# A change to a kernel

A Trainium2 kernel in Tile for eight cores. Each change is traced through the code before it is run; then its result is given, and at the end why.

## The inputs

From the reference program:

~~~python
kernel_name = 'mk_seq_postln_d1_jaxref_r4_f91004'
_drawn_inputs = setup_float32
def setup_float32(seed: int=0):
    np.random.seed(seed)
    _w = jnp.asarray
    def _L0_attn_setup():
        import jax, jax.numpy as jnp
        import numpy as np
        B_SZ, L, D, N, R = (2, 512, 512, 128, 128)
        key = jax.random.key(0)
        ks = jax.random.split(key, 8)
        s = lambda k, shape: jax.random.normal(k, shape, jnp.float32) * 0.02
        return {'x': jax.random.normal(ks[0], (B_SZ, L, D), jnp.float32), 'norm_w': jnp.ones((D,), jnp.float32), 'select_proj_w': s(ks[1], (D, D)), 'select_proj_b': jnp.zeros((D,), jnp.float32), 'select_gate': jnp.ones((D,), jnp.float32), 'x_proj_w': s(ks[2], (R + 2 * N, D)), 'dt_proj_w': s(ks[3], (D, R)), 'dt_proj_b': jnp.zeros((D,), jnp.float32), 'A_log': s(ks[4], (D, N)), 'D_param': jnp.ones((D,), jnp.float32), 'out_proj_w': s(ks[5], (D, D))}
    _L0_attn_in = _L0_attn_setup()
    def _L0_ffn_setup():
        import jax, jax.numpy as jnp
        import numpy as np
        DIM_IN = 512
        DIM_HIDDEN = 2048
        key = jax.random.key(0)
        k_x, k_g, k_u, k_d = jax.random.split(key, 4)
        s_in = 1.0 / np.sqrt(DIM_IN)
        s_hid = 1.0 / np.sqrt(DIM_HIDDEN)
        x = jax.random.normal(k_x, (4, 512, DIM_IN), dtype=jnp.float32)
        w_gate = jax.random.uniform(k_g, (DIM_HIDDEN, DIM_IN), jnp.float32, -s_in, s_in)
        w_up = jax.random.uniform(k_u, (DIM_HIDDEN, DIM_IN), jnp.float32, -s_in, s_in)
        w_down = jax.random.uniform(k_d, (DIM_IN, DIM_HIDDEN), jnp.float32, -s_hid, s_hid)
        return {'x': x, 'w_gate': w_gate, 'w_up': w_up, 'w_down': w_down}
    _L0_ffn_in = _L0_ffn_setup()
    _d = {'L0_attn_x': _L0_attn_in['x'], 'L0_attn_norm_w': _L0_attn_in['norm_w'], 'L0_attn_select_proj_w': _L0_attn_in['select_proj_w'], 'L0_attn_select_proj_b': _L0_attn_in['select_proj_b'], 'L0_attn_select_gate': _L0_attn_in['select_gate'], 'L0_attn_x_proj_w': _L0_attn_in['x_proj_w'], 'L0_attn_dt_proj_w': _L0_attn_in['dt_proj_w'], 'L0_attn_dt_proj_b': _L0_attn_in['dt_proj_b'], 'L0_attn_A_log': _L0_attn_in['A_log'], 'L0_attn_D_param': _L0_attn_in['D_param'], 'L0_attn_out_proj_w': _L0_attn_in['out_proj_w'], 'L0_ffn_w_gate': _L0_ffn_in['w_gate'], 'L0_ffn_w_up': _L0_ffn_in['w_up'], 'L0_ffn_w_down': _L0_ffn_in['w_down']}
    _x0 = _d['L0_attn_x']
    _d['L0_attn_x'] = jax.random.normal(jax.random.fold_in(jax.random.key(0), 1), (2, 1024, 512), dtype=_x0.dtype)
    del _x0
    return _d
def setup_float32(seed=0):
    import zlib
    import numpy as np
    out = dict(_drawn_inputs(seed))
    spreads = {'L0_attn_norm_w': (1.0, 0.2),
     'L0_attn_select_proj_b': (0.0, 0.8),
     'L0_attn_select_gate': (1.0, 0.6),
     'L0_attn_dt_proj_b': (0.0, 0.8),
     'L0_attn_D_param': (1.0, 0.2)}
    factors = {'L0_attn_dt_proj_w': 8.0, 'L0_attn_A_log': 38.692}
    for name, (base, spread) in spreads.items():
        noise = np.random.default_rng([zlib.crc32(name.encode()), seed]).standard_normal(out[name].shape)
        drawn = base * np.exp(spread * noise) if base else spread * noise
        out[name] = jnp.asarray(drawn.astype(out[name].dtype))
    for name, factor in factors.items():
        out[name] = (out[name] * factor).astype(out[name].dtype)
    return out
def setup_inputs():
    return {k: jnp.asarray(v).astype(jnp.bfloat16) for k, v in setup_float32(0).items()}
~~~

## The kernel

This version passes the check below.

~~~python
import concourse.bass as bass
from concourse import mybir
from concourse.kernels.custom_comms.mesh import tile_mesh_allgather_device, tile_mesh_alltoall_device
AF = mybir.ActivationFunctionType
ALU = mybir.AluOpType
F32 = mybir.dt.float32
BF = mybir.dt.bfloat16
PSUM = bass.MemoryType.PSUM
DRAM = bass.MemoryType.DRAM
L = 1024
NCH = 16
GROUP = [list(range(8))]
def input_shard_spec():
    q = ("core_b", "hbm")
    return {
        "L0_attn_dt_proj_w": (q, None),
        "L0_attn_dt_proj_b": (q,),
        "L0_attn_A_log": (q, None),
        "L0_attn_D_param": (q,),
    }
def kernel(tc, ins, outs):
    nc = tc.nc
    out = outs[0]
    M, A = ALU.mult, ALU.add
    x = ins["L0_attn_x"]
    pid = nc.partition_id()
    b = pid // 4
    q = pid % 4
    sg = dict(skip_group_check=True)
    from contextlib import ExitStack
    with ExitStack() as es:
        E = es.enter_context
        P1 = E(tc.tile_pool(name="persist", bufs=1))
        chp = E(tc.tile_pool(name="chain", bufs=3, space=PSUM))
        exp_ = E(tc.tile_pool(name="ex", bufs=3, space=PSUM))
        ffp = E(tc.tile_pool(name="ff", bufs=1, space=PSUM))
        yp = E(tc.tile_pool(name="yp", bufs=1, space=PSUM))
        dp = E(tc.tile_pool(name="dscr", bufs=1, space=DRAM))
        def ch_tile(dt=F32):
            return chp.tile([128, 512], F32, name="ch", tag="ch") if dt == F32 else chp.tile([128, 1024], BF, name="chb", tag="ch")
        ident = P1.tile([128, 128], BF, name="ident")
        ones = P1.tile([128, 128], BF, name="ones")
        zer = P1.tile([128, 128], BF, name="zer")
        AM = P1.tile([128, 32, 128], BF, name="AM")
        dtm = P1.tile([128, 2, L], BF, name="dtm")
        dt2 = P1.tile([128, 4, 2, 32], BF, name="dt2")
        Cb = P1.tile([128, L], BF, name="Cb")
        ybase = P1.tile([128, L], BF, name="ybase")
        wgT = P1.tile([128, 4, 2048], BF, name="wgT")
        wuT = P1.tile([128, 4, 2048], BF, name="wuT")
        wdT = P1.tile([128, 16, 512], BF, name="wdT")
        woT = P1.tile([128, 4, 512], BF, name="woT")
        BT = P1.tile([128, 2, 8, 128], BF, name="BT")
        uT = P1.tile([128, 8, 128], BF, name="uT")
        eps6 = P1.tile([128, 1], F32, name="eps6")
        mhalf = P1.tile([64, 1], F32, name="mhalf")
        uD = [dp.tile([128, 32, 128], BF, name=f"uD{i}") for i in range(3)]
        ap_ = E(tc.tile_pool(name="ap", bufs=4))
        pap = E(tc.tile_pool(name="pap", bufs=2))
        winp = E(tc.tile_pool(name="win", bufs=2))
        wp = E(tc.tile_pool(name="wp", bufs=5))
        vmp = E(tc.tile_pool(name="vmp", bufs=2))
        hp = E(tc.tile_pool(name="hp", bufs=3))
        a_t, pa_t, U_t, ysb_t = {}, {}, {}, {}
        def load_u(tb):
            v = uD[tb % 3][0:32, :, :]
            for ul in range(4):
                r0 = 64 * (ul % 2) + 32 * (ul // 2)
                v = uD[tb % 3][r0:r0 + 32, :, :]
                nc.sync.dma_start(out=bass.AP(v.tensor, v.offset, [[32 * 128 + 128, 32], [1, 128]]), in_=uT[32 * ul:32 * ul + 32, tb, :])
            U = winp.tile([128, 32, 128], BF, name="U", tag="U")
            nc.sync.dma_start(out=U[:], in_=uD[tb % 3][:, :, :])
            U_t[tb] = U
        def e_bank(kind, c, h, rg, early=False):
            hr = slice(64 * h, 64 * h + 64)
            ex = ch_tile() if early else exp_.tile([128, 512], F32, name="ex", tag="ex")
            if kind == "a":
                R = 4
                rhs = dtm[hr, :, c * 64:(c + 1) * 64]
                dst = a_t[c][:]
            else:
                R = 8
                rhs = dt2[hr, c]
                dst = pa_t[c][:]
            exv = ex[:].rearrange("p (r s t) -> p r s t", r=R, s=2)
            dv = dst[:, :, 64 * h:64 * h + 64].rearrange("p t (s r) -> p r s t", s=2)[:, R * rg:R * rg + R]
            mm = [lambda r=r: nc.tensor.matmul(exv[:, r], AM[hr, R * rg + r, :], rhs, start=True, stop=True, **sg) for r in range(R)]
            return mm, lambda: nc.scalar.activation(dv, exv, AF.Exp)
        esched = {}
        for c in range(NCH):
            for rg in range(8):
                esched.setdefault(max(8 * c - 9 + rg, -1), []).append([("a", c, h, rg) for h in range(2)])
        for cc in range(4):
            for k in range(8):
                esched.setdefault(max(k - 2, -1) if cc == 0 else 32 * cc - 22 + 4 * k, []).append([("p", cc, k % 2, k // 2)])
        def e_step(s):
            for n, banks in enumerate(esched.get(s, ())):
                if s < 0:
                    yield
                for kind, c, h, rg in banks:
                    if kind == "a" and c not in a_t:
                        a_t[c] = ap_.tile([128, 64, 128], BF, name="a", tag="a")
                    if kind == "p" and c not in pa_t:
                        pa_t[c] = pap.tile([128, 32, 128], BF, name="pa", tag="pa")
                bs = [e_bank(*bk, early=s < 0 and n % 2 == 1) for bk in banks]
                for r in range(len(bs[0][0])):
                    for mm, _ in bs:
                        mm[r]()
                for _, ac in bs:
                    ac()
        es.enter_context(tc.manual_schedule(engines={mybir.EngineType.PE, mybir.EngineType.DVE, mybir.EngineType.Activation, mybir.EngineType.Pool, mybir.EngineType.SP}))
        pre_pool = tc.tile_pool(name="pre", bufs=1)
        pre = pre_pool.__enter__()
        xTo = pre.tile([128, L], BF, name="xTo")
        wsn = wdT[:, 8:12, :]
        wxn = wdT[:, 12:15, :]
        wdn = pre.tile([128, 128], BF, name="wdn")
        wsT = woT
        wxT = pre.tile([128, 4, 384], BF, name="wxT")
        wdtT = pre.tile([128, 128], BF, name="wdtT")
        wgf = wgT[:].rearrange("p k d -> p (k d)")
        xnt = wgf[:, 0:4096].rearrange("p (t d) -> p t d", t=8)
        xtk = wgf[:, 4096:8192].rearrange("p (t d) -> p t d", t=8)
        xnr = wuT[:, :, 0:L]
        xm = wuT[:, :, L:2 * L]
        zt = wdT[:, 0:8, :]
        HS = [slice(0, 512), slice(512, 1024)]
        nw = pre.tile([128, 4], BF, name="nw")
        sb = pre.tile([128, 4], BF, name="sb")
        sgt = pre.tile([128, 4], BF, name="sgt")
        nwo = pre.tile([128, 1], BF, name="nwo")
        dpb = pre.tile([128, 1], BF, name="dpb")
        Dp = pre.tile([128, 1], BF, name="Dp")
        al = pre.tile([128, 128], BF, name="al")
        nc.sync.dma_start(out=xtk[:, 0:4, :], in_=x[bass.ds(b, 1), 0:512, :].rearrange("o (t p) d -> p (o t) d", p=128))
        nc.scalar.dma_start(out=wsn, in_=ins["L0_attn_select_proj_w"].rearrange("(m p) d -> p m d", p=128))
        nc.sync.dma_start(out=xtk[:, 4:8, :], in_=x[bass.ds(b, 1), 512:1024, :].rearrange("o (t p) d -> p (o t) d", p=128))
        nc.scalar.dma_start(out=al[:], in_=ins["L0_attn_A_log"][:, :])
        nc.scalar.dma_start(out=wdn[:], in_=ins["L0_attn_dt_proj_w"][:, :])
        nc.sync.dma_start(out=wxn, in_=ins["L0_attn_x_proj_w"].rearrange("(m p) d -> p m d", p=128))
        nc.sync.dma_start_transpose(out=xTo[:], in_=x[bass.ds(b, 1), :, bass.ds(q * 128, 128)].rearrange("o t d -> (o t) d"))
        with nc.allow_non_contiguous_dma(reason="small vectors"):
            nc.gpsimd.dma_start(out=nw[:], in_=ins["L0_attn_norm_w"].rearrange("(k p) -> p k", p=128))
            nc.gpsimd.dma_start(out=sgt[:], in_=ins["L0_attn_select_gate"].rearrange("(k p) -> p k", p=128))
            nc.gpsimd.dma_start(out=sb[:], in_=ins["L0_attn_select_proj_b"].rearrange("(k p) -> p k", p=128))
        nc.scalar.preload_act_table_set("natural_log_exp_and_others")
        nc.vector.memset(ones[:], 1.0)
        nc.vector.memset(zer[:], 0.0)
        nc.vector.memset(eps6[:], 1e-6)
        nc.vector.memset(mhalf[:], -0.5)
        nc.gpsimd.memset(ident[:], 0.0)
        nc.gpsimd.affine_select(out=ident[:], in_=ident[:], compare_op=ALU.not_equal, fill=1.0, base=0, pattern=[[-1, 128]], channel_multiplier=1)
        with nc.allow_non_contiguous_dma(reason="small vectors"):
            nc.gpsimd.dma_start(out=dpb[:], in_=ins["L0_attn_dt_proj_b"].rearrange("(p o) -> p o", o=1))
            nc.gpsimd.dma_start(out=nwo[:], in_=ins["L0_attn_norm_w"][bass.ds(q * 128, 128)].rearrange("(p o) -> p o", o=1))
            nc.gpsimd.dma_start(out=Dp[:], in_=ins["L0_attn_D_param"].rearrange("(p o) -> p o", o=1))
        nc.gpsimd.memset(zt.rearrange("p a b -> p (a b)"), 0.0)
        for i in range(3):
            nc.sync.dma_start(out=uD[i][:, :, :].rearrange("p s d -> p (s d)"), in_=zt.rearrange("p a b -> p (a b)"))
        nc.gpsimd.memset(dtm[:], 0.0)
        nc.gpsimd.memset(dt2[:], 0.0)
        nc.gpsimd.memset(BT[:], 0.0)
        nwf = pre.tile([128, 4], F32, name="nwf")
        gtf = pre.tile([128, 4], F32, name="gtf")
        gb = pre.tile([128, 4], F32, name="gb")
        dpbf = pre.tile([128, 1], F32, name="dpbf")
        nwof = pre.tile([128, 1], F32, name="nwof")
        Df = pre.tile([128, 1], F32, name="Df")
        mask = pre.tile([128, 32], F32, name="mask")
        maskb = pre.tile([128, 32], BF, name="maskb")
        ss = pre.tile([128, 8], F32, name="ss")
        lns = pre.tile([128, 8], F32, name="lns")
        rst = pre.tile([128, 8], F32, name="rst")
        wu = exp_.tile([128, 512], F32, name="wu", tag="ex")
        nc.vector.memset(AM[:, 0:4, :].rearrange("p r n -> p (r n)"), 0.0)
        def filler(n):
            for _ in range(n):
                nc.tensor.matmul(wu[:], ones[:], AM[:, 0:4, :].rearrange("p r n -> p (r n)"), start=True, stop=True, **sg)
        ffuse = [False]
        def transpose_block(dst, srcs, on_act=False, scale=None):
            tp = ffp.tile([128, 1024], BF, name="tpf", tag="ff") if len(srcs) == 4 and ffuse[0] else ch_tile(BF)
            n = len(srcs) * 128
            for i, sr in enumerate(srcs):
                nc.tensor.transpose(tp[:, i * 128:(i + 1) * 128], sr, ident[:])
            if on_act:
                nc.scalar.activation(dst, tp[:, 0:n], AF.Copy)
            elif scale is None:
                nc.vector.tensor_copy(dst, tp[:, 0:n])
            else:
                nc.vector.tensor_scalar(dst, tp[:, 0:n], scale, None, M)
        filler(9)
        for t in range(8):
            junk = pre.tile([128, 512], BF, name="junk", tag="junk", bufs=2)
            if t % 2 == 0:
                nc.scalar.activation(junk[:], xtk[:, t, :], AF.Square, accum_out=ss[:, t:t + 1])
            else:
                nc.vector.scalar_tensor_tensor(junk[:], xtk[:, t, :], 1.0, xtk[:, t, :], M, M, accum_out=ss[:, t:t + 1])
            if t % 4 == 3:
                g = slice(t - 3, t + 1)
                nc.scalar.activation(lns[:, g], ss[:, g], AF.Ln, bias=eps6[:], scale=1.0 / 512)
                nc.scalar.activation(rst[:, g], lns[:, g], AF.Exp, scale=-0.5)
            if t == 3:
                nc.vector.tensor_copy(nwf[:], nw[:])
                for k in range(4):
                    transpose_block(wsT[:, k, :], [wsn[:, m, k * 128:(k + 1) * 128] for m in range(4)], scale=nwf[:, k:k + 1])
                filler(3)
                for tt in range(4):
                    nc.vector.tensor_scalar(xnt[:, tt, :], xtk[:, tt, :], rst[:, tt:tt + 1], None, M)
        an = pre.tile([128, 128], BF, name="an")
        nc.scalar.activation(an[:], al[:], AF.Exp)
        nc.vector.tensor_copy(gtf[:], sgt[:])
        nc.vector.tensor_tensor(gb[:], gtf[:], sb[:], M)
        def xn_transposes(h):
            for k in range(4):
                transpose_block(xnr[:, k, HS[h]], [xnt[:, t, k * 128:(k + 1) * 128] for t in range(4 * h, 4 * h + 4)], on_act=(h == 0 and k % 2 == 1))
        def select(h):
            for m in range(4):
                ps = ch_tile()
                for k in range(4):
                    nc.tensor.matmul(ps[:], wsT[:, k, m * 128:(m + 1) * 128], xnr[:, k, HS[h]], start=(k == 0), stop=(k == 3))
                nc.scalar.activation(xm[:, m, HS[h]], ps[:], AF.Sigmoid, bias=gb[:, m:m + 1], scale=gtf[:, m:m + 1])
                nc.vector.tensor_tensor(xm[:, m, HS[h]], xm[:, m, HS[h]], xnr[:, m, HS[h]], M)
        xn_transposes(0)
        for t in range(4, 8):
            nc.vector.tensor_scalar(xnt[:, t, :], xtk[:, t, :], rst[:, t:t + 1], None, M)
        select(0)
        xn_transposes(1)
        nc.vector.tensor_reduce(mask[:], ident[:].rearrange("p (k r) -> p r k", k=4), axis=mybir.AxisListType.X, op=A)
        nc.vector.tensor_scalar(maskb[:], mask[:], -1.0, None, M)
        for g in range(4):
            nc.gpsimd.tensor_tensor(AM[:, 8 * g:8 * g + 8, :], an[:].unsqueeze(1).broadcast_to([128, 8, 128]), maskb[:, 8 * g:8 * g + 8].unsqueeze(2).broadcast_to([128, 8, 128]), M)
        for dst, src in ((dpbf, dpb), (nwof, nwo), (Df, Dp)):
            nc.vector.tensor_copy(dst[:], src[:])
        select(1)
        for k in range(4):
            transpose_block(wxT[:, k, :], [wxn[:, m, k * 128:(k + 1) * 128] for m in range(3)], scale=nwf[:, k:k + 1])
        transpose_block(wdtT[:], [wdn[:]])
        Bb = pre.tile([128, L], BF, name="Bb")
        dtf = pre.tile([128, L], BF, name="dtf")
        uu = pre.tile([128, L], BF, name="uu")
        cbp = pre.tile([128, L], BF, name="cbp")
        def proj(j, h):
            ps = ch_tile()
            for k in range(4):
                nc.tensor.matmul(ps[:], wxT[:, k, j * 128:(j + 1) * 128], xm[:, k, HS[h]], start=(k == 0), stop=(k == 3))
            return ps
        drs = []
        for h in range(2):
            ps = proj(0, h)
            dr = pre.tile([128, 512], BF, name="dr", tag="dr", bufs=2)
            nc.vector.tensor_copy(dr[:], ps[:])
            drs.append(dr)
        nc.scalar.activation(Bb[:, HS[0]], proj(1, 0)[:], AF.Copy)
        for h in range(2):
            ps = ch_tile()
            nc.tensor.matmul(ps[:], wdtT[:], drs[h][:], start=True, stop=True)
            nc.scalar.activation(dtf[:, HS[h]], ps[:], AF.Softplus, bias=dpbf[:])
        def mk_dtm(h):
            for qd in range(4):
                rs_ = slice(32 * qd, 32 * qd + 32)
                nc.vector.tensor_copy(dtm[rs_, qd % 2, HS[h]], dtf[rs_, HS[h]])
        def mk_u(h):
            nc.vector.scalar_tensor_tensor(uu[:, HS[h]], xm[:, bass.ds(q, 1), HS[h]].rearrange("p o t -> p (o t)"), nwof[:], dtf[:, HS[h]], M, M)
        def mk_uT(h):
            transpose_block(uT[:, 4 * h:4 * h + 4, :].rearrange("p a d -> p (a d)"), [uu[:, h * 512 + k * 128:h * 512 + (k + 1) * 128] for k in range(4)])
        def mk_BT(h):
            tp = ffp.tile([128, 1024], BF, name="tpf", tag="ff") if h else ch_tile(BF)
            for k in range(4):
                nc.tensor.transpose(tp[:, k * 128:(k + 1) * 128], Bb[:, h * 512 + k * 128:h * 512 + (k + 1) * 128], ident[:])
            for ul in range(4):
                r0 = 64 * (ul % 2) + 32 * (ul // 2)
                nc.vector.tensor_copy(BT[r0:r0 + 32, ul // 2, 4 * h:4 * h + 4, :].rearrange("p a d -> p (a d)"), tp[32 * ul:32 * ul + 32, 0:512])
        def mk_dt2(h):
            s1 = pre.tile([128, 64, 4], F32, name="s1", tag="f32", bufs=2)
            s2 = pre.tile([128, 64, 2], F32, name="s2", tag="s2")
            s3 = pre.tile([128, 64], F32, name="s3", tag="s3")
            dv = dtf[:, HS[h]].rearrange("p (j i) -> p j i", i=8)
            nc.vector.tensor_tensor(s1[:], dv[:, :, 0:4], dv[:, :, 4:8], A)
            nc.vector.tensor_tensor(s2[:], s1[:, :, 0:2], s1[:, :, 2:4], A)
            nc.vector.tensor_tensor(s3[:], s2[:, :, 0], s2[:, :, 1], A)
            for qd in range(4):
                rs_ = slice(32 * qd, 32 * qd + 32)
                nc.vector.tensor_copy(dt2[rs_, 2 * h:2 * h + 2, qd % 2, :], s3[rs_, :].rearrange("p (c j) -> p c j", c=2))
        def mk_ybase(h):
            hs = HS[h]
            nc.vector.tensor_tensor(cbp[:, hs], Cb[:, hs], Bb[:, hs], M)
            cbu = pre.tile([128, 512], F32, name="cbu", tag="f32", bufs=2)
            ps = exp_.tile([128, 512], F32, name="cb", tag="ex")
            nc.tensor.matmul(ps[:], ones[:], cbp[:, hs], start=True, stop=True)
            nc.vector.tensor_tensor(cbu[:], ps[:], uu[:, hs], M)
            nc.vector.memset(cbu[:].rearrange("p (j i) -> p j i", i=8)[:, :, 7], 0.0)
            nc.vector.scalar_tensor_tensor(ybase[:, hs], xTo[:, hs], Df[:], cbu[:], M, A)
        epre = e_step(-1)
        def e_some(n):
            for _ in range(n):
                next(epre, None)
        mk_dtm(0)
        mk_u(0)
        e_some(2)
        mk_uT(0)
        load_u(0)
        load_u(1)
        e_some(1)
        mk_BT(0)
        mk_dt2(0)
        e_some(2)
        nc.vector.tensor_copy(Cb[:, HS[0]], proj(2, 0)[:])
        e_some(99)
        def pre_rest():
            ffuse[0] = True
            mk_ybase(0)
            yield
            mk_dtm(1)
            yield
            mk_u(1)
            yield
            ps = exp_.tile([128, 512], F32, name="pb", tag="ex")
            for k in range(4):
                nc.tensor.matmul(ps[:], wxT[:, k, 128:256], xm[:, k, HS[1]], start=(k == 0), stop=(k == 3))
            nc.scalar.activation(Bb[:, HS[1]], ps[:], AF.Copy)
            yield
            ps = exp_.tile([128, 512], F32, name="pc", tag="ex")
            for k in range(4):
                nc.tensor.matmul(ps[:], wxT[:, k, 256:384], xm[:, k, HS[1]], start=(k == 0), stop=(k == 3))
            nc.scalar.activation(Cb[:, HS[1]], ps[:], AF.Copy)
            yield
            mk_uT(1)
            yield
            mk_dt2(1)
            yield
            mk_BT(1)
            yield
            mk_ybase(1)
            yield
        ffn_loads = []
        for k in range(4):
            ffn_loads.append((woT[:, k, :], ins["L0_attn_out_proj_w"][:, k * 128:(k + 1) * 128]))
        for k in range(4):
            ffn_loads.append((wgT[:, k, :], ins["L0_ffn_w_gate"][:, k * 128:(k + 1) * 128]))
            ffn_loads.append((wuT[:, k, :], ins["L0_ffn_w_up"][:, k * 128:(k + 1) * 128]))
        for k in range(16):
            ffn_loads.append((wdT[:, k, :], ins["L0_ffn_w_down"][:, k * 128:(k + 1) * 128]))
        ybank = yp.tile([128, 512], F32, name="ybank")
        nc.tensor.matmul(ybank[:], zer[:], Cb[:, 0:512], start=True, stop=True, **sg)
        NU = 32
        ubank, bbt, vt, Hs, mcur = {}, {}, {}, {}, {}
        ylist = {}
        step = [0]
        def y_add(delay, *e):
            ylist.setdefault(step[0] + delay, []).append(e)
        def bu(u, i):
            bk = chp.tile([128, 512], F32, name="ch", tag="ch")
            hr = slice(64 * (u % 2), 64 * (u % 2) + 64)
            Uv = U_t[u // 4][hr].rearrange("p (j i) d -> p i j d", i=8)[:, i]
            nc.tensor.matmul(bk[:].rearrange("p (j d) -> p j d", j=4), BT[hr, (u % 4) // 2, u // 4, :], Uv, start=True, stop=True, **sg)
            return bk
        def ymm(u, jj, i, src):
            t = u * 32 + jj * 8 + i
            col = t % 512
            nc.tensor.matmul(ybank[:, col:col + 1], src, Cb[:, t:t + 1], start=False, stop=True, **sg)
        def a_of(u, i):
            return a_t[u // 2][:].rearrange("p (j i) d -> p j i d", i=8)[:, 4 * (u % 2):4 * (u % 2) + 4, i, :]
        def chain_op(u, i, nb):
            w = wp.tile([128, 4, 128], BF, name="w", tag="w")
            nc.vector.tensor_tensor(w[:], (ubank[u][:] if i == 1 else ubank[u][:].rearrange("p (j d) -> p j d", j=4)), a_of(u, i), M)
            nc.tensor.matmul(nb[:], ident[:], w[:].rearrange("p j d -> p (j d)"), start=False, stop=True, **sg)
            ubank[u] = nb
            if i < 7:
                for jj in range(4):
                    y_add(1, u, jj, i, w[:, jj, :])
            else:
                bb = hp.tile([128, 4, 128], BF, name="bb", tag="bb", bufs=2)
                nc.scalar.activation(bb[:].rearrange("p j d -> p (j d)"), nb[:], AF.Copy)
                bbt[u] = bb
        def h_tile(u):
            if u not in Hs:
                Hs[u] = hp.tile([128, 4, 128], BF, name="H", tag="H")
            return Hs[u]
        def h_v(u, jj):
            if u == 0 and jj == 0:
                nc.vector.memset(h_tile(0)[:, 0, :], 0.0)
            v = vmp.tile([128, 128], BF, name="v", tag="v")
            nc.vector.tensor_tensor(v[:], h_tile(u)[:, jj, :], pa_t[u // 8][:, (u % 8) * 4 + jj, :], M)
            vt["v"] = v
        def h_add(u, jj):
            dst = h_tile(u)[:, jj + 1, :] if jj < 3 else h_tile(u + 1)[:, 0, :]
            nc.vector.tensor_tensor(dst, vt["v"][:], bbt[u][:, jj, :], A)
            y_add(1, u, jj, 7, dst)
        def m_op(u, i):
            mt = mmp.tile([128, 4, 128], BF, name="m", tag="m")
            prev = Hs[u][:] if i == 0 else mcur[u][:]
            eng = nc.vector if i == 0 or (i == 1 and u % 4 == 3) else nc.gpsimd
            eng.tensor_tensor(mt[:], a_of(u, i), prev, M)
            mcur[u] = mt
            for jj in range(4):
                y_add(3, u, jj, i, mt[:, jj, :])
        def evac(cc):
            ysb_t[cc] = ysp.tile([128, 256], BF, name="ysb", tag="ysb")
            col = (cc % 2) * 256
            nc.vector.tensor_tensor(ysb_t[cc][:], ybank[:, col:col + 256], ybase[:, cc * 256:(cc + 1) * 256], A)
            if cc < 2:
                nc.vector.memset(ybank[:, col:col + 256], 0.0)
        def layernorm(dst, src):
            st = fp.tile([64, 6], F32, name="st", tag="st", bufs=2)
            mv = fp.tile([64, 2], F32, name="mv", tag="mv", bufs=2)
            rs = fp.tile([64, 1], F32, name="rs", tag="rs", bufs=2)
            nc.vector.bn_stats(st[:], src)
            nc.vector.bn_aggr(mv[:], st[:])
            nc.vector.tensor_scalar(rs[:], mv[:, 1:2], 1e-5, None, A)
            yield
            nc.gpsimd.tensor_tensor(rs[:], rs[:], mhalf[:], ALU.pow)
            yield
            yield
            nc.vector.tensor_scalar(dst, src, mv[:, 0:1], rs[:], ALU.subtract, M)
        def post(cc):
            xtok = fp.tile([64, 512], BF, name="xtok", tag="xtok", bufs=1)
            for bb in range(2):
                nc.sync.dma_start(out=xtok[32 * bb:32 * bb + 32, :], in_=x[bb].rearrange("(c r t) d -> c r t d", r=8, t=32)[cc][bass.ds(pid, 1)].rearrange("o t d -> (o t) d"))
            rc = ysp.tile([128, 8, 32], BF, name="rc", tag="rc")
            tile_mesh_alltoall_device(tc, rc[:], ysb_t[cc][:].rearrange("p (s t) -> p s t", s=8), replica_groups=GROUP)
            for _ in range(7):
                yield
            rc2 = fp.tile([128, 4, 2, 32], BF, name="rc2", tag="rc2", bufs=1)
            nc.vector.tensor_copy(rc2[:], rc[:].rearrange("p (b k) t -> p k b t", b=2))
            yield
            po = ffp.tile([64, 512], F32, name="po", tag="ff")
            for k in range(4):
                lt = rc2[:, k].rearrange("p b t -> p (b t)")
                nc.tensor.matmul(po[:], lt, woT[:, k, :], start=(k == 0), stop=(k == 3))
            yield
            r = fp.tile([64, 512], F32, name="r", tag="r", bufs=1)
            nc.vector.tensor_tensor(r[:], po[:], xtok[:], A)
            h1 = fp.tile([64, 512], BF, name="h1", tag="h1", bufs=1)
            yield from layernorm(h1[:], r[:])
            yield
            tp = ffp.tile([128, 4, 256], BF, name="tp", tag="ff")
            for k in range(4):
                nc.tensor.transpose(tp[:, k, 0:64], h1[:, k * 128:(k + 1) * 128], ident[0:64, 0:64])
            yield
            hT = fp.tile([128, 4, 64], BF, name="hT", tag="hT", bufs=1)
            nc.vector.tensor_copy(hT[:], tp[:, :, 0:64])
            yield
            gT = fp.tile([128, 16, 64], BF, name="gT", tag="gT", bufs=1)
            gu = ffp.tile([128, 2, 2, 2, 64], F32, name="gu", tag="ff")
            def silu(pc):
                g = gu[:, pc % 2]
                t2 = fp.tile([128, 2, 64], BF, name="t2", tag="t2", bufs=2)
                nc.vector.scalar_tensor_tensor(t2[:], t1s[pc][:], 1.0, g[:, 0], A, M)
                nc.vector.scalar_tensor_tensor(gT[:, pc * 2:pc * 2 + 2, :], t2[:], 0.5, g[:, 1], M, M)
            t1s = {}
            for pc in range(8):
                for w, wt in enumerate((wgT, wuT)):
                    for ht in range(2):
                        hh = pc * 2 + ht
                        for k in range(4):
                            nc.tensor.matmul(gu[:, pc % 2, w, ht, :], wt[:, k, hh * 128:(hh + 1) * 128], hT[:, k, :], start=(k == 0), stop=(k == 3), **sg)
                t1s[pc] = fp.tile([128, 2, 64], F32, name="t1", tag="t1", bufs=2)
                nc.scalar.activation(t1s[pc][:], gu[:, pc % 2, 0], AF.Tanh, scale=0.5)
                if pc:
                    silu(pc - 1)
                yield
            silu(7)
            yield
            pd = ffp.tile([128, 4, 64], F32, name="pd", tag="ff")
            for k in range(4):
                for hh in range(16):
                    nc.tensor.matmul(pd[:, k, :], wdT[:, hh, k * 128:(k + 1) * 128], gT[:, hh, :], start=(hh == 0), stop=(hh == 15), **sg)
                    if hh % 8 == 7:
                        yield
            dT = fp.tile([128, 4, 64], BF, name="dT", tag="hT", bufs=1)
            nc.scalar.activation(dT[:], pd[:], AF.Copy)
            yield
            pt = ffp.tile([64, 1024], BF, name="pt", tag="ff")
            for k in range(4):
                nc.tensor.transpose(pt[:, k * 128:(k + 1) * 128], dT[:, k, :], ident[:])
            yield
            r2 = fp.tile([64, 512], F32, name="r2", tag="r", bufs=1)
            nc.vector.tensor_tensor(r2[:], pt[:, 0:512], h1[:], A)
            ot = fp.tile([64, 512], BF, name="ot", tag="ot", bufs=1)
            yield from layernorm(ot[:], r2[:])
            yield
            ev = dp.tile([64, 8, 512], BF, name=f"ev{cc}") if cc < 3 else ap_.tile([64, 8, 512], BF, name="evs", tag="a")
            tile_mesh_allgather_device(tc, ev[:], ot[:], "R p f -> S p R f", replica_groups=GROUP)
            for bb in range(2):
                nc.sync.dma_start(out=out[bb, cc * 256:(cc + 1) * 256, :].rearrange("(r t) d -> t r d", r=8), in_=ev[32 * bb:32 * bb + 32, :, :])
            yield
        posts = []
        def post_slice():
            for g in list(posts):
                try:
                    next(g)
                except StopIteration:
                    posts.remove(g)
        rest = pre_rest()
        for s in range(4 * (NU + 3)):
            step[0] = s
            if s == 11:
                for _ in rest:
                    pass
                pre_pool.__exit__(None, None, None)
                mmp = E(tc.tile_pool(name="mmp", bufs=10))
                ysp = E(tc.tile_pool(name="ysp", bufs=2))
                fp = E(tc.tile_pool(name="fp", bufs=1))
            ph = s % 4
            u0, uh, um = s // 4, s // 4 - 2, s // 4 - 3
            if ph == 1 and u0 % 4 == 1 and 1 <= u0 // 4 < 7:
                load_u(u0 // 4 + 1)
            if 12 <= s < 12 + len(ffn_loads):
                nc.sync.dma_start_transpose(out=ffn_loads[s - 12][0], in_=ffn_loads[s - 12][1])
            act = [(u, i) for u, i in ((u0 - 1, ph + 4), (u0, ph)) if 0 <= u < NU]
            for _ in e_step(s):
                pass
            nbs = {}
            for u, i in act:
                nbs[u] = bu(u, i)
                if i == 0:
                    b0 = hp.tile([128, 4, 128], BF, name="b0", tag="b0", bufs=1)
                    nc.scalar.activation(b0[:].rearrange("p j d -> p (j d)"), nbs[u][:], AF.Copy)
                    ubank[u] = b0
            yl = ylist.pop(s, [])
            half = len(yl) // 2
            ops = [(u, i) for u, i in act if i > 0]
            parts = [yl[:half], yl[half:]]
            for k in range(2):
                if k < len(ops):
                    chain_op(*ops[k], nbs[ops[k][0]])
                for yy in parts[k]:
                    ymm(*yy)
                if k == 0 and 0 <= uh < NU:
                    h_v(uh, ph)
            if 0 <= uh < NU:
                h_add(uh, ph)
            if 0 <= um < NU:
                for i in ((0, 1, 2), (3,), (4, 5), (6,))[ph]:
                    m_op(um, i)
            if um >= 8 and um % 8 == 0 and ph == 3:
                cc = um // 8 - 1
                evac(cc)
                posts.append(post(cc))
            post_slice()
            if s < 11:
                next(rest, None)
        for k in sorted(ylist):
            for yy in ylist[k]:
                ymm(*yy)
        evac(3)
        posts.append(post(3))
        while posts:
            post_slice()
~~~

## The check

Each version is built for the chip and then run in the instruction-level simulator with its race detector on. The run must end, and the outputs must be finite and agree with the reference within bounds. A version can fail by a data race, a semaphore race, a deadlock, NaN or inf, wrong values, a read of memory that it has not written, or a refusal by the build. The simulator fills memory that was never written with NaN and refuses most reads of bytes that still belong to an earlier tile. Tile gives a tile its slot at its first write; tiles of one tag take their slots in the order in which the code first writes them, while other ready work may be reordered; a deadlock over slots is found when the kernel is built.

## Change 1, to the kernel above

~~~diff
--- before.py
+++ after.py
@@ -389,7 +389,7 @@
         def m_op(u, i):
             mt = mmp.tile([128, 4, 128], BF, name="m", tag="m")
             prev = Hs[u][:] if i == 0 else mcur[u][:]
-            eng = nc.vector if i == 0 or (i == 1 and u % 4 == 3) else nc.gpsimd
+            eng = nc.vector if i == 0 or (i == 1 and u % 2 == 1) else nc.gpsimd
             eng.tensor_tensor(mt[:], a_of(u, i), prev, M)
             mcur[u] = mt
             for jj in range(4):
@@ -441,26 +441,22 @@
             nc.vector.tensor_copy(hT[:], tp[:, :, 0:64])
             yield
             gT = fp.tile([128, 16, 64], BF, name="gT", tag="gT", bufs=1)
-            gu = ffp.tile([128, 2, 2, 2, 64], F32, name="gu", tag="ff")
-            def silu(pc):
-                g = gu[:, pc % 2]
-                t2 = fp.tile([128, 2, 64], BF, name="t2", tag="t2", bufs=2)
-                nc.vector.scalar_tensor_tensor(t2[:], t1s[pc][:], 1.0, g[:, 0], A, M)
-                nc.vector.scalar_tensor_tensor(gT[:, pc * 2:pc * 2 + 2, :], t2[:], 0.5, g[:, 1], M, M)
-            t1s = {}
-            for pc in range(8):
+            for pc in range(4):
+                gu = ffp.tile([128, 2, 4, 64], F32, name="gu", tag="ff")
                 for w, wt in enumerate((wgT, wuT)):
-                    for ht in range(2):
-                        hh = pc * 2 + ht
+                    for ht in range(4):
+                        hh = pc * 4 + ht
                         for k in range(4):
-                            nc.tensor.matmul(gu[:, pc % 2, w, ht, :], wt[:, k, hh * 128:(hh + 1) * 128], hT[:, k, :], start=(k == 0), stop=(k == 3), **sg)
-                t1s[pc] = fp.tile([128, 2, 64], F32, name="t1", tag="t1", bufs=2)
-                nc.scalar.activation(t1s[pc][:], gu[:, pc % 2, 0], AF.Tanh, scale=0.5)
-                if pc:
-                    silu(pc - 1)
+                            nc.tensor.matmul(gu[:, w, ht, :], wt[:, k, hh * 128:(hh + 1) * 128], hT[:, k, :], start=(k == 0), stop=(k == 3), **sg)
+                    if w == 0:
+                        yield
+                t1 = fp.tile([128, 4, 64], F32, name="t1", tag="t1", bufs=1)
+                nc.scalar.activation(t1[:], gu[:, 0], AF.Tanh, scale=0.5)
                 yield
-            silu(7)
-            yield
+                t2 = fp.tile([128, 4, 64], BF, name="t2", tag="t2", bufs=1)
+                nc.vector.scalar_tensor_tensor(t2[:], t1[:], 1.0, gu[:, 0], A, M)
+                nc.vector.scalar_tensor_tensor(gT[:, pc * 4:pc * 4 + 4, :], t2[:], 0.5, gu[:, 1], M, M)
+                yield
             pd = ffp.tile([128, 4, 64], F32, name="pd", tag="ff")
             for k in range(4):
                 for hh in range(16):
@@ -474,7 +470,7 @@
             for k in range(4):
                 nc.tensor.transpose(pt[:, k * 128:(k + 1) * 128], dT[:, k, :], ident[:])
             yield
-            r2 = fp.tile([64, 512], F32, name="r2", tag="r", bufs=1)
+            r2 = fp.tile([64, 512], F32, name="r2", tag="r2", bufs=1)
             nc.vector.tensor_tensor(r2[:], pt[:, 0:512], h1[:], A)
             ot = fp.tile([64, 512], BF, name="ot", tag="ot", bufs=1)
             yield from layernorm(ot[:], r2[:])
@@ -498,7 +494,7 @@
                 for _ in rest:
                     pass
                 pre_pool.__exit__(None, None, None)
-                mmp = E(tc.tile_pool(name="mmp", bufs=10))
+                mmp = E(tc.tile_pool(name="mmp", bufs=9))
                 ysp = E(tc.tile_pool(name="ysp", bufs=2))
                 fp = E(tc.tile_pool(name="fp", bufs=1))
             ph = s % 4
~~~

### Trace

1. The hunks, in order.
 - `m_op`: tile i=1 goes to `nc.vector` for odd u, instead of u%4==3. It touches tag "m", `a_t` and `mcur`.
 - FFN middle of `post`: one `gu` bank used by eight trips with a lagged `silu` becomes four `gu` tiles `[128, 2, 4, 64]` F32 of tag "ff". `t1` and `t2` double in size and go to bufs=1; `t1s` and `silu` go; the yields change.
 - `r2` gets its own tag "r2" instead of sharing "r".
 - `mmp` goes from bufs=10 to 9.

2. `m_op`, u=1, i=1. The operands are `a_of(1,1)` and `mcur[1][:]`, both BF16 in SBUF from partition 0, with a BF16 output of the same shape `[128,4,128]`. VectorE already runs this form for i=0. Does the write-then-read on VectorE lack a wait? `mcur[1]` is written by the i=0 instruction just in front. The Trainium skill's VectorE page warns that the pipeline flush does not make a same-engine read-after-write safe and that a semaphore is needed. Tile tracks this RAW on the tile and generates the semaphore; none is handwritten. Both inputs start in quadrant 0, so the held/hang rule for inputs in different quadrants does not apply. The i=2 reader stays on GpSimd and waits across engines. Closed.

3. `mmp` with 9 slots. `m_op` writes 3, 1, 2, 1 tiles in phases 0 to 3. The readers come from `y_add(3, ...)`, and `ymm` of step s is emitted before `m_op` of step s. When step s writes, only tiles of steps s-2, s-1 and s can still have readers later in the code. The three-step sums are 6 (phases 0,1,2), 4 (1,2,3), 6 (2,3,0) and 5 (3,0,1). The ninth-previous tile therefore always has all its readers earlier in the code: at phase 2 the live tiles number 6, below 9. The chained `mcur` reader is the next tile, also earlier. At the end, s=139 writes the last tile, and its `ymm` come from the flush `for k in sorted(ylist)` with no later m tile waiting. No cycle arises here.

4. Space. Pools before `mmp`, bytes per partition: persist 77120, ap 65536, pap 16384, win 16384, wp 5120, vmp 512, hp 6144; sum 187200. New late pools:
 - mmp 9 × 1024 = 9216; ysp 4 × 512 = 2048.
 - fp: st, mv and rs 192, xtok 1024, rc2 512, r 2048, h1 1024, hT 512, gT 2048, t1 1024, t2 512, r2 2048, ot 1024; sum 11968.
 The total is 210432. The usable space is about 208 KiB, leaving about 2,400. The earlier `pre` pool, on the same base, is about 23968 against 23232 for the three late pools, so the peak before step 11 (about 211168) is higher than the new one. Net growth is 2048 − 1024 = 1024. The bodies of the mesh collectives are not printed, so any scratch of theirs is not counted. It fits on the printed lines.

5. The `gu` tile. 2·4·64 = 512 F32 = 2048 bytes, exactly one bank. First trip pc=0: w=0 writes `gu[:, 0, ht, :]` for ht 0..3, each a closed group of k 0..3; then a yield; then w=1 writes `gu[:, 1, ht, :]`. Does `start=True` of a later group spoil the gate half? The Trainium skill's PSUM page says it clears bits over the bank, not data, and each group is finished before the next begins. The gate data therefore survive the yield. Closed.

6. Indices. hh = pc*4+ht runs 0..3 at pc=0, 8..11 at pc=2, 12..15 at pc=3. `gT[:, pc*4:pc*4+4, :]` is `[128,4,64]`, matching `t2`, `t1`, `gu[:, 0]` and `gu[:, 1]`. All 16 blocks are written before `pd` reads them. The arithmetic is (tanh(g/2)+1)·g·0.5·up, the same as before. Each VectorE instruction has one PSUM input; `t2` and `gT` are in SBUF. ScalarE's tanh reads PSUM and writes F32 SBUF. Legal.

7. Engine conflict on the bank: tanh follows the up matmuls in the code, the VectorE pair follows tanh through `t1`, and the next `gu` waits for that slot. Tile serializes same-bank pairs on different engines. `t1` at bufs=1 is rewritten by pc+1's tanh, after pc's `t2` instruction in the code. Nothing waits forward.

8. Is `ff` (bufs=1) or any bufs=1 fp tile held while another `post` needs it? The slices of one post are now:
 - 1 xtok load and alltoall; 8 `rc2`; 9 `po`; 10 `r` and first layernorm; 13 `h1`; 14 `tp`; 15 `hT`.
 - 16-27 the four `gu` trips; 28-35 `pd`; 36 `dT`; 37 `pt`; 38 `r2`, which reads `pt`; 41 `ot`; 42 allgather.
 Posts 0, 1, 2 start at steps 47, 79, 111, so the gap is 32. The newer post's `po` (9) meets slice 41 of the older, past its last `ff` read at 38.

9. Last gap: the loop ends at s=139, where post 2 has run slice 29. Post 3 slice 1 then pairs with post 2 slice 30: a gap of 29. Post 3's `po` at 9 meets post 2's slice 38. `for g in list(posts)` runs post 2 first, so `nc.vector.tensor_tensor(r2[:], pt[:, 0:512], ...)` is emitted before the `po` matmuls. The slot release needs only earlier instructions. There is no margin to spare, but the order holds.

10. Tag "r" at that gap: post 3 writes `r` in slice 10, beside post 2's slice 39. Post 2's `r2` is read until slice 41. With a shared one-slot tag, `r` would precede that reader on VectorE; `tag="r2"` keeps them in separate slots. The earlier `r` of post 2 was last read in its slice 13. Closed by the new tag.

11. Other tags at gap 29. `st`, `mv`, `rs` have two slots: post 2's second layernorm holds one from 38 to 41 and post 3's first takes the other at 39, free since slice 13. `h1` of post 3 (13) meets slice 42, after the read in 38. `hT` (15) comes after `dT`'s last read in 37. `xtok` at slice 30 follows the read in 10, and `rc2` at 37 follows the read in 9. `ot` is written only at 41. `evs` in tag "a" is untouched.

12. Weighing. The riskiest access is post 3's `po` entering the single `ff` slot in the same slice as post 2's `r2` read of `pt`; the list order of `post_slice` closes it. Next is `r` beside a live `r2`, closed by `tag="r2"`. Space is below the earlier peak, and nine m slots cover six live tiles. No fault is found; the forecast is a pass.

Verdict before the run: it passes the check (chance of passing: 91 in 100).

### Result

The version passed the check.

## Why change 1 passed

A near version deadlocked:

~~~text
concourse.bass_interp.DeadlockException: Deadlock detected!
Tile r_7332 (needed by I-7333, InstTensorTensor from kernel.py::432) is waiting for a slot of tag 'r' (without tag= or offset=, a tile's tag is its name) of pool 'fp' (bufs=1); all of that tag's slots are held by r2_7317.
If the tiles on a line above must be live at the same time, raise bufs= for their tag or give some of them another tag.
Core 0, ins I-7338, InstBNStats from kernel.py::407 deadlocked waiting for instruction I-7333, InstTensorTensor from kernel.py::432 to complete in instruction I-7338
[cut]
~~~

From that version to this one:

~~~diff
--- before.py
+++ after.py
@@ -471,5 +471,5 @@
                 nc.tensor.transpose(pt[:, k * 128:(k + 1) * 128], dT[:, k, :], ident[:])
             yield
-            r2 = fp.tile([64, 512], F32, name="r2", tag="r", bufs=1)
+            r2 = fp.tile([64, 512], F32, name="r2", tag="r2", bufs=1)
             nc.vector.tensor_tensor(r2[:], pt[:, 0:512], h1[:], A)
             ot = fp.tile([64, 512], BF, name="ot", tag="ot", bufs=1)
@@ -495,5 +495,5 @@
                     pass
                 pre_pool.__exit__(None, None, None)
-                mmp = E(tc.tile_pool(name="mmp", bufs=10))
+                mmp = E(tc.tile_pool(name="mmp", bufs=9))
                 ysp = E(tc.tile_pool(name="ysp", bufs=2))
                 fp = E(tc.tile_pool(name="fp", bufs=1))
~~~

The easiest place to break is tag "r" in the last pair of posts. The longer FFN middle (twelve `gu` slices instead of nine including `silu(7)`) moves `r2` from slice 35 to slice 38 and the last read of `r2`, in `layernorm`, from 38 to 41. Post 2 starts at s=111 and has run 29 slices when the loop ends at s=139, so post 3 trails it by 29. Post 3 writes `r` in its slice 10, beside post 2's slice 39, between the write of `r2` and its last read. The original kernel shared tag "r" safely, because there the last read fell in slice 38.

In the near version `r2` had `tag="r", bufs=1`. The message says that `r_7332` waits for a slot held by `r2_7317`, with the `InstBNStats` behind it. In the code `r2`'s final read, `nc.vector.tensor_scalar(dst, src, ...)` in slice 41, stands later on VectorE than this write of `r`. `manual_schedule` lists that engine as DVE and likely keeps its code order, so the slot could not be freed. The line `tag="r2"` gives `r2` a slot of its own. The rule that a slot stays held until its readers finish comes from the message and the code. `bufs=9` only gives back 1024 bytes; six m tiles are live at most.

On a chip. No chip run of this version is shown, and a pass in the simulator leaves that open.

The trace in hindsight. The forecast was right. Step 10 decided it: post 3's slice 10 beside post 2's slice 39, with the `r2` read at 41, is the wait that the near version's message shows. Recounted: the slice table of step 8, the gap of 29, the live m tiles (6, 4, 6, 5) and the 210432 bytes all hold. Step 12 put `po` in the `ff` slot ahead of `r`, while the near version's run met `r`. Step 4 rests on left-out lines for any scratch of the collectives; the result settles that it builds. It also settles the doubts over the `ff` slot and the nine m slots for the build and the simulator.

To carry over. When a change adds yields to a generator that runs in overlapping copies, recount at the smallest gap between copies which slice of the older one still reads each one-slot tag that the newer one writes, above all tags shared by two tiles.
